# A change to a kernel

A Trainium2 kernel in Tile for eight cores. Each change is traced through the code before it is run; then its result is given, and at the end why.

## The reference

~~~python
import numpy as np
import jax
import jax.numpy as jnp
def _softmax(x, axis=-1):
    return jax.nn.softmax(x, axis=axis)
def _gelu(x):
    return jax.nn.gelu(x, approximate=True)
def _silu(x):
    return jax.nn.silu(x)
def _sigmoid(x):
    return jax.nn.sigmoid(x)
def _layernorm(x, axis=-1, eps=1e-05):
    m = jnp.mean(x, axis=axis, keepdims=True)
    v = jnp.var(x, axis=axis, keepdims=True)
    return (x - m) / jnp.sqrt(v + eps)
def _scatter_add(tgt, idx, src, axis=0):
    return tgt.at[idx].add(src)
def _segment_sum(src, seg, n):
    return jax.ops.segment_sum(src, seg, n)
kernel_name = 'mk_adj_resnorm_d2_adj_r2_957858'
def setup_float32(seed: int=0):
    np.random.seed(seed)
    _w = jnp.asarray
    def _rec_inputs():
        import jax
        import jax.numpy as jnp
        _gk = jax.random.key(0)
        x = -0.000125 + 0.9999 * jax.random.normal(jax.random.fold_in(_gk, 1), (16, 512, 512), jnp.float32)
        _a = jax.random.bernoulli(jax.random.fold_in(_gk, 2), 0.00390625, (16, 512, 512))
        _a = jnp.logical_or(_a, jnp.swapaxes(_a, -1, -2))
        _a = jnp.logical_or(_a, jnp.eye(512, dtype=bool))
        _af = _a.astype(jnp.float32)
        _af = _af * jax.random.uniform(jax.random.fold_in(_gk, 3), (16, 512, 512), jnp.float32, 0.05, 0.999994)
        adj = _af
        return (x, adj)
    x, adj = _rec_inputs()
    def _L0_gnn_setup():
        import jax, jax.numpy as jnp
        import numpy as np
        B, N, H, E = (64, 256, 512, 4)
        BN_EPS = 1e-05
        key = jax.random.key(0)
        ks = jax.random.split(key, 6)
        x = jax.random.normal(ks[0], (B, N, H), dtype=jnp.float32)
        adj = jax.random.uniform(ks[1], (B, N, N), dtype=jnp.float32)
        stdv = 1.0 / np.sqrt(H)
        expert_w = jax.random.uniform(ks[2], (E, H, H), minval=-stdv, maxval=stdv, dtype=jnp.float32)
        r_std = 1.0 / np.sqrt(H)
        router_w = jax.random.uniform(ks[3], (H, E), minval=-r_std, maxval=r_std, dtype=jnp.float32)
        router_b = jax.random.uniform(ks[4], (E,), minval=-r_std, maxval=r_std, dtype=jnp.float32)
        bn_gamma = jnp.ones((E, H), dtype=jnp.float32)
        bn_beta = jnp.zeros((E, H), dtype=jnp.float32)
        return {'x': x, 'adj': adj, 'router_w': router_w, 'router_b': router_b, 'expert_w': expert_w, 'bn_gamma': bn_gamma, 'bn_beta': bn_beta}
    _L0_gnn_all = _L0_gnn_setup()
    _L0_gnn_in = {k: v for k, v in _L0_gnn_all.items() if k in ('router_w', 'router_b', 'expert_w', 'bn_gamma', 'bn_beta')}
    del _L0_gnn_all
    def _L1_gnn_setup():
        import jax, jax.numpy as jnp
        import numpy as np
        NUM_HEADS = 16
        key = jax.random.key(0)
        ks = jax.random.split(key, 7)
        B, N, D = (16, 256, 512)
        return {'x': jax.random.normal(ks[0], (B, N, D), dtype=jnp.float32), 'spatial_encoding': jax.random.normal(ks[1], (B, N, N), dtype=jnp.float32), 'edge_encoding': jax.random.normal(ks[2], (B, N, N), dtype=jnp.float32), 'Wq': jax.random.normal(ks[3], (D, D), dtype=jnp.float32) * D ** (-0.5), 'Wk': jax.random.normal(ks[4], (D, D), dtype=jnp.float32) * D ** (-0.5), 'Wv': jax.random.normal(ks[5], (D, D), dtype=jnp.float32) * D ** (-0.5), 'Wo': jax.random.normal(ks[6], (D, D), dtype=jnp.float32) * D ** (-0.5)}
    _L1_gnn_all = _L1_gnn_setup()
    _L1_gnn_in = {k: v for k, v in _L1_gnn_all.items() if k in ('Wq', 'Wk', 'Wv', 'Wo')}
    del _L1_gnn_all
    return {'x': x, 'adj': adj, 'L0_gnn_router_w': _L0_gnn_in['router_w'], 'L0_gnn_router_b': _L0_gnn_in['router_b'], 'L0_gnn_expert_w': _L0_gnn_in['expert_w'], 'L0_gnn_bn_gamma': _L0_gnn_in['bn_gamma'], 'L0_gnn_bn_beta': _L0_gnn_in['bn_beta'], 'L1_gnn_Wq': _L1_gnn_in['Wq'], 'L1_gnn_Wk': _L1_gnn_in['Wk'], 'L1_gnn_Wv': _L1_gnn_in['Wv'], 'L1_gnn_Wo': _L1_gnn_in['Wo']}
def reference_float32(x, adj, L0_gnn_router_w, L0_gnn_router_b, L0_gnn_expert_w, L0_gnn_bn_gamma, L0_gnn_bn_beta, L1_gnn_Wq, L1_gnn_Wk, L1_gnn_Wv, L1_gnn_Wo):
    import jax
    import jax.numpy as jnp
    def _L0_gnn_ref(x, adj, router_w, router_b, expert_w, bn_gamma, bn_beta):
        import jax, jax.numpy as jnp
        import numpy as np
        B, N, H, E = (64, 256, 512, 4)
        BN_EPS = 1e-05
        scores = x.mean(axis=1) @ router_w + router_b
        top1 = jnp.argmax(scores, axis=-1)
        n_exp = expert_w.shape[0]
        W = expert_w[top1]
        support = jnp.einsum('bnh,bhk->bnk', x, W)
        out = jnp.einsum('bnm,bmk->bnk', adj, support)
        s = jax.ops.segment_sum(out.sum(axis=1), top1, num_segments=n_exp)
        ss = jax.ops.segment_sum((out * out).sum(axis=1), top1, num_segments=n_exp)
        cnt = jax.ops.segment_sum(jnp.ones_like(top1, dtype=out.dtype), top1, num_segments=n_exp) * out.shape[1]
        cnt = jnp.maximum(cnt, 1.0)[:, None]
        mean = s / cnt
        var = ss / cnt - mean * mean
        m = mean[top1][:, None, :]
        inv = jax.lax.rsqrt(var[top1][:, None, :] + BN_EPS)
        y = (out - m) * inv * bn_gamma[top1][:, None, :] + bn_beta[top1][:, None, :]
        return jax.nn.relu(y)
    def _L1_gnn_ref(x, spatial_encoding, edge_encoding, Wq, Wk, Wv, Wo):
        import jax, jax.numpy as jnp
        import numpy as np
        NUM_HEADS = 16
        B, N, D = x.shape
        H = NUM_HEADS
        hd = D // H
        scale = D ** (-0.5)
        def split_heads(t):
            return t.reshape(B, N, H, hd).transpose(0, 2, 1, 3)
        q = split_heads(x @ Wq.T)
        k = split_heads(x @ Wk.T)
        v = split_heads(x @ Wv.T)
        bias = (spatial_encoding + edge_encoding)[:, None]
        a = jnp.einsum('bhnd,bhmd->bhnm', q, k) * scale + bias
        row_nonzero = jnp.any(a != 0, axis=-1, keepdims=True)
        a = jnp.where(row_nonzero, a, -jnp.inf)
        p = jax.nn.softmax(a, axis=-1)
        p = jnp.where(jnp.isnan(p), 0.0, p)
        o = jnp.einsum('bhnm,bhmd->bhnd', p, v)
        o = o.transpose(0, 2, 1, 3).reshape(B, N, D)
        return o @ Wo.T
    x = _layernorm(x + _L0_gnn_ref(x, adj, L0_gnn_router_w, L0_gnn_router_b, L0_gnn_expert_w, L0_gnn_bn_gamma, L0_gnn_bn_beta), axis=-1)
    x = _layernorm(x + _L1_gnn_ref(x, adj, adj, L1_gnn_Wq, L1_gnn_Wk, L1_gnn_Wv, L1_gnn_Wo), axis=-1)
    return x
_drawn_inputs = setup_float32
def setup_float32(seed=0):
    import zlib
    import numpy as np
    out = dict(_drawn_inputs(seed))
    spreads = {'L0_gnn_bn_gamma': (1.0, 0.2), 'L0_gnn_bn_beta': (0.0, 0.1)}
    factors = {'L1_gnn_Wq': 3.478, 'L1_gnn_Wk': 3.484}
    for name, (base, spread) in spreads.items():
        noise = np.random.default_rng([zlib.crc32(name.encode()), seed]).standard_normal(out[name].shape)
        drawn = base * np.exp(spread * noise) if base else spread * noise
        out[name] = jnp.asarray(drawn.astype(out[name].dtype))
    for name, factor in factors.items():
        out[name] = (out[name] * factor).astype(out[name].dtype)
    return out
def setup_inputs():
    return {k: jnp.asarray(v).astype(jnp.bfloat16) for k, v in setup_float32(0).items()}
def reference(**inputs):
    out = reference_float32(**{k: v.astype(jnp.float32) for k, v in inputs.items()})
    return jax.tree.map(lambda v: v.astype(jnp.bfloat16), out)
~~~

## The kernel

This version passes the check below. Parts that the changes do not touch are left out, as marked.

~~~python
import contextlib
from collections import deque
import numpy as np
import concourse.bass as bass
from concourse import mybir
from concourse.kernels.custom_comms.operand import get_peer_info
from concourse.libnrt import ArmIdentity
F32 = mybir.dt.float32
BF16 = mybir.dt.bfloat16
I32 = mybir.dt.int32
AF = mybir.ActivationFunctionType
ALU = mybir.AluOpType
AX = mybir.AxisListType
PE = mybir.EngineType.PE
POOL = mybir.EngineType.Pool
ACT = mybir.EngineType.Activation
DVE = mybir.EngineType.DVE
SP = mybir.EngineType.SP
NB = 2
N = 512
D = 512
T = 4
NE = 4
NH = 16
HD = 32
BN_EPS = 1e-5
LN_EPS = 1e-5
LMID = 10.0
LDEV = 50.0
NG = 2 * T + 3
VMAX = 1e30
ADJ2 = 36.0
QK = 60.0
GROUPS = [list(range(8))]
def input_shard_spec():
    return {
        "x": (("core_a", "core_b", "hbm"), None, None),
        "adj": (("core_a", "core_b", "hbm"), None, None),
    }
def kernel(tc, ins, outs):
# ... lines 41 to 56 left out
    with contextlib.ExitStack() as st:
# ... lines 58 to 65 left out
        def bank(dt=F32):
            return ps[0].tile([128, 512 if dt == F32 else 1024], dt, name="s", tag="s")
        def olbank(dt=F32):
            return po.tile([128, 512 if dt == F32 else 1024], dt, name="ol", tag="ol")
        def fbank():
            return pf.tile([128, 512], F32, name="f", tag="f")
# ... lines 72 to 75 left out
        xn = [wp.tile([128, T, D], BF16, name=f"xn{b}", tag=f"A{b}") for b in range(NB)]
        an = [wp.tile([128, T, N], BF16, name=f"an{b}", tag=f"B{b}") for b in range(NB)]
        identf = cp.tile([128, 128], F32, name="identf")
        self32 = cp.tile([128, 16], F32, name="self32")
        rwb = cp.tile([128, T, NE], BF16, name="rwb")
        rbb = cp.tile([128, NE], BF16, name="rbb")
        gb = cp.tile([32, 128], BF16, name="gb")
        wraw = {}
        def load_w(w):
            wraw[w] = wp.tile([128, T, D], BF16, name=f"raw{w}", tag=f"R{w}")
            nc.sync.dma_start(out=wraw[w][:], in_=ins[f"L1_gnn_{w}"][:, :].rearrange("(t p) h -> p t h", p=128))
        nc.scalar.dma_start(out=identf[:], in_=ident_d[:, :])
        for b in range(NB):
            xv = x[b].rearrange("(t p) d -> p t d", p=128)
            av_ = adj[b].rearrange("(t p) m -> p t m", p=128)
            for dst, src in ((an[b], av_), (xn[b], xv)):
                if b == 0:
                    for i in range(2):
                        nc.sync.dma_start(out=dst[:, 2 * i : 2 * i + 2, :], in_=src[:, 2 * i : 2 * i + 2, :])
                else:
                    nc.sync.dma_start(out=dst[:], in_=src)
        for w in ("Wq", "Wk", "Wv"):
# ... lines 98 to 103 left out
        warm = cp.tile([128, 512], BF16, name="warm")
        nc.vector.memset(warm[:], 0.0)
        def warm_pe(n, mk=fbank, w=None):
            w = mk() if w is None else w
            for _ in range(n):
                nc.tensor.matmul(w[:], lhsT=warm[:, 0:128], rhs=warm[:], start=True, stop=True)
        warm_pe(6)
        ones_f = cp.tile([128, 128], F32, name="ones_f")
        nc.vector.memset(ones_f[:], 1.0)
        ones32 = cp.tile([128, 32], BF16, name="ones32")
        nc.vector.memset(ones32[:], 1.0)
        head32 = cp.tile([128, 32], BF16, name="head32")
# ... lines 116 to 118 left out
        inv_d = cp.tile([128, 1], BF16, name="inv_d")
        nc.vector.memset(inv_d[:], 1.0 / D)
        eps = cp.tile([128, 1], F32, name="eps")
        nc.vector.memset(eps[:], LN_EPS)
        identb = cp.tile([128, 128], BF16, name="identb")
        nc.vector.tensor_copy(identb[:], identf[:])
        rwf = cp.tile([128, T, NE], F32, name="rwf")
        nc.vector.tensor_copy(rwf[:], rwb[:])
        def rsqrt_ln(dst, src):
            nc.scalar.activation(dst, src, AF.Ln, bias=eps[:])
        def rsqrt_exp(dst):
            nc.scalar.activation(dst, dst, AF.Exp, scale=-0.5)
        def rsqrt_eps(dst, src):
            rsqrt_ln(dst, src)
            rsqrt_exp(dst)
        xT = [wp.tile([128, T, N], BF16, name=f"xT{b}", tag=f"X{b}") for b in range(NB)]
        aT = [wp.tile([128, T, N], BF16, name=f"aT{b}", tag=f"D{b}") for b in range(NB)]
        eT = [wp.tile([128, T, N], BF16, name=f"eT{b}") for b in range(NB)]
        oT = [wp.tile([128, T, N], BF16, name=f"oT{b}", tag=f"Z{b}") for b in range(NB)]
        tT = [wp.tile([128, T, N], BF16, name=f"tT{b}", tag=f"F{b}") for b in range(NB)]
        wsel = [wp.tile([128, T, D], BF16, name=f"wsel{b}", tag=f"C{b}") for b in range(NB)]
        ST = cp.tile([128, NB, T, 2], F32, name="ST")
        xs = cp.tile([128, NB, T], F32, name="xs")
        sc = cp.tile([1, NB, NE], F32, name="sc")
        oh1 = cp.tile([1, NB, NE], F32, name="oh1")
        oh = cp.tile([128, NB, NE], F32, name="oh")
        idx = cp.tile([1, NB], I32, name="idx")
        iota = self32[:, 10:14]
        def transpose4(src, outs_, t_outer):
            order = [(t, h) for t in range(T) for h in range(T)] if t_outer else [(t, h) for h in range(T) for t in range(T)]
            for t, h in order:
                nc.tensor.transpose(
                    outs_[h][:, t * 128 : (t + 1) * 128], src[:, t, h * 128 : (h + 1) * 128], identb[:]
                )
        def x_transpose(b):
            tps = [bank(BF16), olbank(BF16), olbank(BF16), bank(BF16)]
            transpose4(xn[b], tps, False)
            for h in range(T):
                nc.scalar.activation(xT[b][:, h, :], tps[h][:, 0:512], AF.Copy, accum_out=xs[:, b, h : h + 1])
        def adj_transpose(b):
            tps = [bank(BF16), olbank(BF16), bank(BF16), olbank(BF16)]
            transpose4(an[b], tps, b == 0)
            for m in range(T):
                if m % 2 and b == 0:
                    nc.scalar.activation(aT[b][:, m, :], tps[m][:, 0:512], AF.Copy)
                else:
                    nc.vector.tensor_copy(aT[b][:, m, :], tps[m][:, 0:512])
        def route(b):
# ... lines 167 to 174 left out
            mx = sp.tile([1, 1], F32, name="mx")
            nc.vector.tensor_reduce(mx[:], sc[:, b, :], axis=AX.X, op=ALU.max)
            pen = sp.tile([1, NE], F32, name="pen")
            nc.vector.tensor_scalar(pen[:], sc[:, b, :], mx[:], 4.0, op0=ALU.is_lt, op1=ALU.mult)
            nc.vector.tensor_tensor(pen[:], pen[:], iota[0:1, :], op=ALU.add)
            mi = sp.tile([1, 1], F32, name="mi")
# ... lines 181 to 189 left out
        def agg(b, hs=range(T), extra_dve=None):
            for h in hs:
                tps = bank()
                for m in range(T):
                    nc.tensor.matmul(
                        tps[:], lhsT=xn[b][:, m, h * 128 : (h + 1) * 128], rhs=aT[b][:, m, :],
                        start=m == 0, stop=m == T - 1,
                    )
                nc.vector.tensor_copy(tT[b][:, h, :], tps[:])
                if extra_dve:
                    extra_dve(h)
        def expert(b, extra_act=None, extra_dve=None):
            for k in range(T):
# ... lines 203 to 208 left out
                bs = sp.tile([128, 6], F32, name="bs")
# ... lines 210 to 216 left out
        rsw = {w: cp.tile([128, T], F32, name=f"rs{w}") for w in ("Wq", "Wk", "Wv")}
        def row_mean(w, t):
            junk = sp.tile([128, D], BF16, name="junk")
            nc.scalar.activation(junk[:], wraw[w][:, t, :], AF.Copy, scale=1.0 / D, accum_out=rsw[w][:, t : t + 1])
        def center(w, t, eng=nc.vector):
            eng.tensor_scalar(wraw[w][:, t, :], wraw[w][:, t, :], rsw[w][:, t : t + 1], None, op0=ALU.subtract)
        goodp = cp.tile([128, NG], F32, name="goodp")
        lacc = cp.tile([128, 256], F32, name="lacc")
        nc.gpsimd.memset(lacc[:], 0.0)
        aq = [wp.tile([128, 7, 1, N], BF16, name=f"aq{b}", tag=["G3", "G2"][b]) for b in range(NB)]
        def adj_square(b):
            for m in range(T):
                nc.gpsimd.tensor_tensor(aq[b][:, m, 0, :], aT[b][:, m, :], aT[b][:, m, :], op=ALU.mult)
        def adj_guard_mm():
            f = bank()
            for b in range(NB):
                for m in range(T):
                    for t in range(T):
                        nc.tensor.matmul(
                            f[:, b * T + t : b * T + t + 1], lhsT=aq[b][:, m, 0, t * 128 : (t + 1) * 128],
                            rhs=ones32[:, 0:1], start=b == 0 and m == 0 and t == 0,
                            stop=b == NB - 1 and m == T - 1 and t == T - 1,
                        )
            return f
        def adj_guard(f):
            arow = cp.tile([128, 2 * T], F32, name="arow")
            nc.vector.tensor_copy(arow[:], f[:, 0 : 2 * T])
            nc.vector.tensor_scalar(goodp[:, 0 : 2 * T], arow[:], ADJ2, None, op0=ALU.is_le)
            nc.vector.scalar_tensor_tensor(
                goodp[:, 0 : 2 * T], arow[:], 0.0, goodp[:, 0 : 2 * T], op0=ALU.is_gt, op1=ALU.mult
            )
        def exp_adj(b):
            for h in range(2):
                nc.scalar.activation(eT[b][:, 2 * h : 2 * h + 2], aT[b][:, 2 * h : 2 * h + 2], AF.Exp, scale=2.0)
# ... lines 251 to 261 left out
        for t in range(T):
            row_mean("Wq", t)
        agg(1, range(0, 2), extra_dve=lambda h: center("Wq", h))
        route(1)
        exp_adj(1)
        agg(1, range(2, 4), extra_dve=lambda h: center("Wq", h))
        for t in range(T):
            row_mean("Wk", t)
        gbT = cp.tile([128, 2, NE, T], F32, name="gbT")
        gsel = cp.tile([128, 2, NB, T], F32, name="gsel")
# ... lines 272 to 276 left out
        ohs = cp.tile([16, NE], F32, name="ohs")
        nc.vector.tensor_scalar(ohs[:], oh[0:16, 0, :], self32[0:16, 8:9], None, op0=ALU.mult)
        nc.vector.scalar_tensor_tensor(ohs[:], oh[0:16, 1, :], self32[0:16, 9:10], ohs[:], op0=ALU.mult, op1=ALU.add)
        oha = cp.tile([128, NE], F32, name="oha")
        with tc.collective(replica_groups=GROUPS, shared_outs=[oha[:]], sems=1) as cc:
            (recv,) = cc.sems
            inc = cc.remote_dma_broadcast_einops(oha[:], ohs[:], remote_sem=recv, repeat="R p f -> S (R p) f")
            cc.wait_inc(recv, inc, acquire=[oha[:]])
        def row_mean_v(k):
            row_mean("Wv", k)
            center("Wv", k, nc.gpsimd)
        expert(0, extra_act=row_mean_v, extra_dve=lambda k: center("Wk", k, nc.gpsimd if k == 3 else nc.vector))
        gps = olbank(BF16)
        nc.tensor.transpose(gps[:, 0:32], gb[:], identb[0:32, 0:32])
        gtmp = [cp.tile([128, 2, T, NE], F32, name=f"gtmp{b}") for b in range(NB)]
        match = cp.tile([128, NB], F32, name="match")
        mtmp = cp.tile([128, NB, NE], F32, name="mtmp")
        cnt = cp.tile([128, NB], F32, name="cnt")
        rcnt = cp.tile([128, NB], F32, name="rcnt")
        selm = cp.tile([128, NB, 8], F32, name="selm")
        def gsel_mul(b):
            nc.vector.tensor_tensor(
                gtmp[b][:], gbT[:].rearrange("p a e t -> p a t e"),
                oh[:, b, :].unsqueeze(1).unsqueeze(1).to_broadcast([128, 2, T, NE]), op=ALU.mult,
            )
        def gsel_sum(b):
            nc.vector.tensor_reduce(gsel[:, :, b, :], gtmp[b][:], axis=AX.X, op=ALU.add)
        def route_jobs(k):
            if k == 0:
                nc.vector.tensor_copy(gbT[:], gps[:, 0:32].rearrange("p (a e t) -> p a e t", a=2, e=NE))
                nc.vector.tensor_tensor(
                    mtmp[:], oh[:], oha[:].unsqueeze(1).to_broadcast([128, NB, NE]), op=ALU.mult
                )
            elif k == 1:
                gsel_mul(0)
                nc.vector.tensor_reduce(match[:], mtmp[:], axis=AX.X, op=ALU.add)
            elif k == 2:
                gsel_mul(1)
                gsel_sum(0)
        def count_jobs():
            cps = olbank()
            nc.tensor.matmul(cps[:, 0:NB], lhsT=ones_f[:], rhs=match[:], start=True, stop=True)
            yield lambda: nc.vector.tensor_scalar(cnt[:], cps[:, 0:NB], 0.125, 1.0 / N, op0=ALU.mult, op1=ALU.max)
            yield lambda: gsel_sum(1)
            yield lambda: nc.vector.reciprocal(rcnt[:], cnt[:])
            yield lambda: nc.vector.tensor_tensor(match[:], match[:], rcnt[:], op=ALU.mult)
            yield lambda: nc.vector.tensor_tensor(
                selm[:], match[:].unsqueeze(2).to_broadcast([128, NB, 8]),
                self32[:, 0:8].unsqueeze(1).to_broadcast([128, NB, 8]), op=ALU.mult,
            )
        expert(1, extra_dve=route_jobs)
        wT = {w: wp.tile([128, T, D], BF16, name=f"wT{w}") for w in ("Wq", "Wk", "Wv", "Wo")}
        def transpose_w(w, act=(1, 3), tiles=range(T), after=lambda: None, late=False):
            evacs = []
            for h in tiles:
# ... lines 332 to 334 left out
                if h in act:
                    evacs.append(lambda h=h, tp=tp: nc.scalar.activation(wT[w][:, h, :], tp[:, 0:512], AF.Copy))
                else:
                    evacs.append(lambda h=h, tp=tp: nc.vector.tensor_copy(wT[w][:, h, :], tp[:, 0:512]))
                if not late:
                    evacs.pop()()
                after()
            return lambda: [evac() for evac in evacs]
        transpose_w("Wo", act=range(T))
        sq = cp.tile([128, NB, T], F32, name="sq")
# ... lines 345 to 348 left out
        stm = cp.tile([16, 128], F32, name="stm")
        nc.vector.tensor_copy(stm[:], sps[0:16, 0:128])
        sta = cp.tile([128, 128], F32, name="sta")
        with tc.collective(replica_groups=GROUPS, shared_outs=[sta[:]], sems=1) as cc:
            (recv,) = cc.sems
            inc = cc.remote_dma_broadcast_einops(sta[:], stm[:], remote_sem=recv, repeat="R p f -> S (R p) f")
            cc.wait_inc(recv, inc, acquire=[sta[:]])
        jobs = deque(count_jobs())
        def next_job():
            if jobs:
                jobs.popleft()()
# ... lines 360 to 366 left out
        m2 = cp.tile([128, NB, T], F32, name="m2")
        mean = cp.tile([128, NB, T], F32, name="mean")
# ... lines 369 to 371 left out
        av = cp.tile([128, NB, T], F32, name="av")
        bv = cp.tile([128, NB, T], F32, name="bv")
        rs = cp.tile([128, NB, T], F32, name="rs")
        rsqrt_eps(rs[:], m2[:])
        nc.vector.tensor_tensor(bv[:], mean[:], gsel[:, 0], op=ALU.mult)
        transpose_w("Wv", act=(), tiles=range(2))
# ... lines 378 to 388 left out
        G = []
        ob = [wp.tile([128, T, D], BF16, name=f"ob{b}", tag=["RWv", "RWo"][b]) for b in range(NB)]
        oTn = [wp.tile([128, T, N], BF16, name=f"oTn{b}", tag=["RWq", "RWk"][b]) for b in range(NB)]
        zT = [wp.tile([128, T, N], BF16, name=f"zT{b}", tag=f"F{b}") for b in range(NB)]
        zs = [wp.tile([128, T, N], BF16, name=f"zs{b}", tag=f"C{b}") for b in range(NB)]
        qT = [wp.tile([128, T, N], BF16, name=f"qT{b}", tag=f"A{b}") for b in range(NB)]
        kT = [wp.tile([128, T, N], BF16, name=f"kT{b}", tag=f"B{b}") for b in range(NB)]
        V = [wp.tile([128, T, D], BF16, name=f"V{b}", tag=f"D{b}") for b in range(NB)]
        rstd = [cp.tile([128, T], F32, name=f"rstd{b}") for b in range(NB)]
        zq = {}
        ys = {}
        def y_tile(b, k):
            y = ys[b, k] = sp.tile([128, N], BF16, name="y", bufs=4)
            nc.scalar.activation(y[:], oT[b][:, k, :], AF.Relu, scale=av[:, b, k : k + 1], bias=bv[:, b, k : k + 1])
        for b in range(NB):
            zq[b] = wp.tile([128, 7, 1, N], BF16, name=f"zq{b}", tag=["G2", "G4"][b])[:, 0:T, 0]
        def y_tile2(b, k, eng):
            y = ys[b, k] = sp.tile([128, N], BF16, name="y", bufs=4)
            eng.tensor_scalar(
                y[:], oT[b][:, k, :], av[:, b, k : k + 1], bv[:, b, k : k + 1], op0=ALU.mult, op1=ALU.add
            )
            eng.tensor_scalar_max(y[:], y[:], 0.0)
        def z_tile(b, k, eng, eng2):
            eng.tensor_tensor(zT[b][:, k, :], ys.pop((b, k))[:], xT[b][:, k, :], op=ALU.add)
            if eng2 is not None:
                eng2.tensor_tensor(zq[b][:, k, :], zT[b][:, k, :], zT[b][:, k, :], op=ALU.mult)
        def stats_mm(b, f, ks=range(T), first=True, last=True):
            for k in ks:
                for t in range(T):
                    for i, src in enumerate((zT[b], zq[b])):
                        nc.tensor.matmul(
                            f[:, 2 * t + i : 2 * t + i + 1], lhsT=src[:, k, t * 128 : (t + 1) * 128],
                            rhs=inv_d[:], start=first and k == ks[0] and t == 0 and i == 0,
                            stop=last and k == ks[-1] and t == T - 1 and i == 1,
                        )
        mzs, vzs = {}, {}
        mhalf = cp.tile([128, T], F32, name="mhalf")
        nc.gpsimd.memset(mhalf[:], -0.5)
        def stats_dve(b, f):
            mz = f[:, 0 : 2 * T].rearrange("p (t i) -> p t i", i=2)
            mc = mzs[b] = cp.tile([128, T], F32, name=f"mz{b}")
            nc.vector.tensor_copy(mc[:], mz[:, :, 0])
            vz = vzs[b] = cp.tile([128, T], F32, name=f"vz{b}")
            nc.vector.tensor_tensor(vz[:], mz[:, :, 0], mc[:], op=ALU.mult)
            nc.vector.tensor_tensor(vz[:], mz[:, :, 1], vz[:], op=ALU.subtract)
        rbc = [wp.tile([128, N], F32, name=f"rbc{b}")[:] for b in range(NB)]
        ksq = wp.tile([128, T, N], BF16, name="ksq", tag="F0")
        qsq = wp.tile([128, T, N], BF16, name="qsq", tag="X0")
        qk_max = cp.tile([128, 2], F32, name="qk_max")
        def qk_square(d, w):
            src, dst = (qT, qsq) if w == "Wq" else (kT, ksq)
            nc.gpsimd.tensor_tensor(dst[:, d, :], src[1][:, d, :], src[1][:, d, :], op=ALU.mult)
        def qk_norms(w, f):
            src = qsq if w == "Wq" else ksq
            if w == "Wq":
                warm_pe(2, w=f)
            for d in range(T):
                nc.tensor.matmul(f[32 * d : 32 * d + 32, :], lhsT=head32[:], rhs=src[:, d, :], start=True, stop=True)
        def qk_norm_max(w, f):
            i = int(w == "Wq")
            nc.vector.tensor_reduce(qk_max[:, i : i + 1], f[:], axis=AX.X, op=ALU.max)
        def bcast_mm(b, f, ts=range(T)):
            for t in ts:
                nc.tensor.transpose(
                    f[:, t * 128 : (t + 1) * 128], rstd[b][:, t : t + 1].to_broadcast([128, 128]), identf[:]
                )
        def bcast_post(b, f):
            nc.vector.tensor_copy(rbc[b], f[:])
        def zscale(b):
            for k in range(T):
                nc.gpsimd.tensor_tensor(zs[b][:, k, :], zT[b][:, k, :], rbc[b], op=ALU.mult)
        def qk_mm(b, d, w, f):
            for h in range(T):
                nc.tensor.matmul(
                    f[:], lhsT=wT[w][:, h, d * 128 : (d + 1) * 128], rhs=zT[b][:, h, :], start=h == 0, stop=h == T - 1
                )
        def qk_post(b, d, w, f, rb=None, n=slice(0, N)):
            dst = qT if w == "Wq" else kT
            nc.vector.tensor_tensor(dst[b][:, d, n], f[:, n], (rbc[b] if rb is None else rb)[:, n], op=ALU.mult)
        def v_mm(b, t, f, hs=range(T)):
            for h in hs:
                nc.tensor.matmul(
                    f[:], lhsT=zT[b][:, h, t * 128 : (t + 1) * 128], rhs=wT["Wv"][:, h, :], start=h == 0, stop=h == T - 1
                )
        def v_post(b, t, f):
            nc.vector.tensor_scalar(V[b][:, t, :], f[:], rstd[b][:, t : t + 1], None, op0=ALU.mult)
        def wo_mm(b, t, f, ds=range(T), first=True, last=True):
            for d in ds:
                nc.tensor.matmul(
                    f[:], lhsT=oTn[b][:, d, t * 128 : (t + 1) * 128], rhs=wT["Wo"][:, d, :],
                    start=first and d == ds[0], stop=False if not last else d == ds[-1],
                )
        def res_mm(b, t, f):
            for k in range(T):
                nc.tensor.matmul(
                    f[:, k * 128 : (k + 1) * 128], lhsT=zs[b][:, k, t * 128 : (t + 1) * 128], rhs=identb[:],
                    start=k == 0, stop=False,
                )
        lnv = {}
        mvs = cp.tile([128, NB * T, 3], F32, name="mvs")
        def ln_copy(b, t, f):
            z2 = sp.tile([128, D], BF16, name="z2", bufs=4)
            lnv[b, t] = z2, mvs[:, b * T + t]
            nc.vector.tensor_copy(z2[:], f[:])
        def ln_stats(b, t, src=None):
            z2, mvt = lnv[b, t]
            bs = sp.tile([128, 6], F32, name="lbs")
            nc.vector.bn_stats(bs[:], z2[:])
            nc.vector.bn_aggr(mvt[:, 0:2], bs[:])
        def ln_act(b, t):
            mvt = lnv[b, t][1]
            rsqrt_eps(mvt[:, 2:3], mvt[:, 1:2])
        def ln_out(b, t, eng, cols=slice(0, D), pop=True):
            z2, mvt = lnv.pop((b, t)) if pop else lnv[b, t]
            eng.tensor_scalar(
                ob[b][:, t, cols], z2[:, cols], mvt[:, 0:1], mvt[:, 2:3], op0=ALU.subtract, op1=ALU.mult
            )
        outv = out[:, :, :].rearrange("(r b) (t p) c -> b p r t c", b=NB, p=128)
        def root_wait(arm, which, cc, recv):
            base = arm.logical - arm.logical % 8
            total = 0
            for s in range(1, 8):
                total += get_peer_info(pa_of[base + s], pa_of[base]).peer_dma_mask.bit_count()
            cc.wait_inc(recv, total * len(which), acquire=[G[i][:] for i in which])
        def send(i, cc, recv, wait=False):
            g = G[i]
            b, t0, nt, cols = chunks[i]
            for arm in tc.SwitchCoreId([POOL], n=128):
                r = arm.logical % 8
                root = pa_of[arm.logical - r]
                if r == 0:
                    cc.wait_entry_barrier(synchronizes=[g[:]])
                    if wait:
                        root_wait(arm, [i], cc, recv)
                else:
                    info = get_peer_info(arm.pa, root)
                    dst, src = g[:, r - 1], ob[b][:, t0 : t0 + nt, cols]
                    if nt > 1:
                        dst, src = dst.rearrange("p t c -> p (t c)"), src.rearrange("p t c -> p (t c)")
                    else:
                        dst, src = dst[:, 0], src[:, 0]
                    cc.remote_dma(
                        dst, src, remote_sem=recv, pid=info.peer_pid, routing_id=info.peer_routing_id,
                        dma_engine_mask=info.peer_dma_mask,
                    )
            nc.sync.dma_start(
                out=outv[b, :, 0, t0 : t0 + nt, cols], in_=ob[b][:, t0 : t0 + nt, cols], cond=pid == 0
            )
        def receive(which, cc, recv):
            for arm in tc.SwitchCoreId([POOL], n=128):
                if arm.logical % 8 == 0:
                    root_wait(arm, which, cc, recv)
            store(which)
        def store(which):
            for i in which:
                b, t0, nt, cols = chunks[i]
                for t in range(nt):
                    nc.sync.dma_start(out=outv[b, :, 1:8, t0 + t, cols], in_=G[i][:, :, t], cond=pid == 0)
        plan, early, dve_jobs, act_jobs, rx_jobs = {}, {}, {}, {}, {}
        def run_pe(g):
            if g not in plan:
                warm_pe(2)
            for mm, post, mk in plan.pop(g, []):
                f = mk()
                mm(f)
                early.setdefault(g, []).append(lambda post=post, f=f: post(f, g))
        def run(jobs, g):
            for fn in jobs.pop(g, []):
                fn()
        def unit(g, mm, post, mk=fbank):
            plan.setdefault(g, []).append((mm, post, mk))
        def qk_unit(g, b, d, w, mk=fbank):
            unit(g, lambda f: qk_mm(b, d, w, f), lambda f, g: qk_post(b, d, w, f), mk)
        def v_unit(g, b, t, mk=fbank):
            unit(g, lambda f: v_mm(b, t, f), lambda f, g: v_post(b, t, f), mk)
        def act_rsqrt(g, dst, src):
            act_jobs.setdefault((g, 0), []).append(lambda: rsqrt_ln(dst, src))
            act_jobs.setdefault((g, 1), []).append(lambda: rsqrt_exp(dst))
        def wo_unit(g, b, t):
            def mm(f):
                res_mm(b, t, f)
                wo_mm(b, t, f, first=False)
            def post(f, g):
                ln_copy(b, t, f)
                done = g + 2
                if g == 30:
                    done = g + 1
                    ln_stats(b, t)
                else:
                    dve_jobs.setdefault(g, []).append(lambda: ln_stats(b, t))
                mvt = lnv[b, t][1]
                if b:
                    act_rsqrt(done, mvt[:, 2:3], mvt[:, 1:2])
                elif t % 2:
                    pair = mvs[:, t - 1 : t + 1]
                    act_rsqrt(g + 2, pair[:, :, 2:3], pair[:, :, 1:2])
                else:
                    return
                def finish():
                    if b == 0:
                        ln_out(b, t - 1, nc.vector)
                    ln_out(b, t, nc.vector)
                    cc = opened[0]
                    for i, (cb, t0, nt, _) in enumerate(chunks):
                        if (cb, t0 + nt - 1) == (b, t):
                            send(i, cc, cc.sems[i], wait=i == 0)
                            if i == 0:
                                rx_jobs.setdefault(g + 5, []).append(lambda: store([0]))
                                continue
                            rx_jobs.setdefault({23: 27, 26: 30}.get(g, len(groups) + (g == 30)), []).append(lambda i=i: receive([i], cc, cc.sems[i]))
                dve_jobs.setdefault(done, []).append(finish)
            unit(g, mm, post)
        groups = []
        for q in range(T):
            for n0 in (0, 256):
                for m0 in (0, 2):
                    groups.append((0, n0, 256, q, range(m0, m0 + 2)))
        for n0, nw in ((0, 256), (256, 128), (384, 128)):
            for q in range(T):
                for m0 in range(0, T, 512 // nw):
                    groups.append((1, n0, nw, q, range(m0, m0 + 512 // nw)))
        pool_steps = range(18, 30)
        pool_steps2 = (20, 22, 24, 26)
        p2s, ols = {}, {}
        def scores(g):
            b, n0, nw, q, ms = groups[g]
            pair = ps[1].tile([128, 2, 512], F32, name="s2")
            tiles = [pair[:, 0], pair[:, 1], bank()[:], bank()[:]]
            for i, m in enumerate(ms):
                for j in range(4):
                    nc.tensor.matmul(
                        tiles[j][:, i * nw : (i + 1) * nw],
                        lhsT=kT[b][32 * j : 32 * j + 32, q, m * 128 : (m + 1) * 128],
                        rhs=qT[b][32 * j : 32 * j + 32, q, n0 : n0 + nw],
                        start=True, stop=True,
                    )
            return pair[:], tiles[2], tiles[3]
        def probs(g, tiles):
            b, n0, nw, q, ms = groups[g]
            nm = len(ms)
            p = pp.tile([128, 4, nm, nw], BF16, name="p", bufs=2)
            p2 = pp.tile([128, 4, nm, nw], BF16, name="p2", bufs=4)
            for e, j in enumerate((1, 2, 3)):
                if e:
                    dst, src = p[:, j], tiles[e].rearrange("p (a n) -> p a n", a=nm)
                else:
                    dst, src = p[:, 0:2].rearrange("p h a n -> p h (a n)"), tiles[0]
                nc.scalar.activation(dst, src, AF.Exp, scale=float(D) ** -0.5)
                if j % 2:
                    shared = g in (pool_steps if j == 3 else pool_steps2)
                    step = nm // 2 if shared else 2
                    for i in range(0, nm, step):
                        (nc.gpsimd if shared and i else nc.vector).tensor_tensor(
                            p2[:, j - 1 : j + 1, i : i + step], p[:, j - 1 : j + 1, i : i + step],
                            eT[b][:, ms[0] + i : ms[0] + i + step, n0 : n0 + nw]
                            .unsqueeze(1).to_broadcast([128, 2, step, nw]),
                            op=ALU.mult,
                        )
                run(act_jobs, (g, e))
                if j == 1:
                    run(early, g)
            p2s[g] = p2
        def pv(g):
            b, n0, nw, q, ms = groups[g]
            if ms[0] == 0:
                ols[b, n0, q] = olbank()
            ol = ols[b, n0, q]
            p2 = p2s.pop(g)
            for i, m in enumerate(ms):
                for j in range(4):
                    h = 4 * q + j
                    nc.tensor.matmul(
                        ol[32 * j : 32 * j + 32, 0:nw], lhsT=V[b][:, m, h * 32 : h * 32 + 32], rhs=p2[:, j, i, :],
                        start=m == 0, stop=False,
                    )
                for j in range(4):
                    nc.tensor.matmul(
                        ol[32 * j : 32 * j + 32, nw : 2 * nw], lhsT=ones32[:], rhs=p2[:, j, i, :],
                        start=False, stop=m == T - 1,
                    )
        def ends_block(g):
            return 0 <= g and groups[g][4][-1] == T - 1
        lns = {}
        def norm_ln(g):
            b, n0, nw, q, ms = groups[g]
            ol = ols[b, n0, q]
            ln = sp.tile([128, nw], F32, name="ln", bufs=4)[:]
            lns[g] = ln, sp.tile([128, nw], F32, name="lr", bufs=3)
            nc.scalar.activation(ln, ol[:, nw : 2 * nw], AF.Ln, scale=float(np.exp(-LMID)))
        def norm_exp(g):
            ln, lr = lns[g]
            nc.scalar.activation(lr[:], ln, AF.Exp, scale=-1.0)
        def norm_mul(g):
            b, n0, nw, q, ms = groups[g]
            ol = ols.pop((b, n0, q))
            ln, lr = lns.pop(g)
            nc.vector.scalar_tensor_tensor(
                oTn[b][:, q, n0 : n0 + nw], ol[:, 0:nw], float(np.exp(-LMID)), lr[:], op0=ALU.mult, op1=ALU.mult
            )
            if b == 0:
                nc.gpsimd.tensor_tensor(lacc[:, 0:nw], lacc[:, 0:nw], lr[:], op=ALU.add)
        flag = cp.tile([1, NG], F32, name="flag")
        flags = cp.tile([1, 8, NG], F32, name="flags")
        nbad = cp.tile([1, 1], I32, name="nbad")
        lmx = cp.tile([128, 3], F32, name="lmx")
        def flag_check():
            nc.vector.tensor_tensor(lmx[:, 1:2], qk_max[:, 0:1], qk_max[:, 1:2], op=ALU.mult)
            nc.vector.tensor_reduce(lmx[:, 2:3], mvs[:, 0:T, 1], axis=AX.X, op=ALU.add)
            for i, bound in ((0, np.exp(LDEV)), (1, QK**2 * D), (2, VMAX)):
                nc.vector.tensor_scalar(
                    goodp[:, NG - 3 + i : NG - 2 + i], lmx[:, i : i + 1], float(bound), None, op0=ALU.is_le
                )
        def flag_mm(f):
            warm_pe(3, w=f)
            nc.tensor.matmul(f[0:1, 0 : NG], lhsT=ones_f[:, 0:1], rhs=goodp[:], start=True, stop=True)
        def flag_post(f):
            nc.vector.tensor_copy(flag[:], f[0:1, 0 : NG])
            flag_inc.append(flag_bcast(opened[0]))
        flag_inc = []
        def flag_bcast(cc):
            return cc.remote_dma_broadcast_einops(
                flags[:], flag[:], remote_sem=cc.sems[len(G)], repeat="R p f -> S p R f"
            )
        def flag_recv(cc, inc):
            cc.wait_inc(cc.sems[len(G)], inc, acquire=[flags[:]])
            total = sp.tile([1, 1], F32, name="total")
            nc.vector.tensor_reduce(total[:], flags[:].rearrange("p r f -> p (r f)"), axis=AX.X, op=ALU.add)
            nc.vector.tensor_scalar(nbad[:], total[:], -1.0, 8.0 * 128 * (NG), op0=ALU.mult, op1=ALU.add)
        def slow_path():
            scale = float(D) ** -0.5
            for b in range(NB):
                ad = wp.tile([128, T, N], BF16, name=f"ad{b}", tag=f"eT{b}")
                nc.sync.dma_start(out=ad[:], in_=adj[b].rearrange("(t p) m -> p t m", p=128))
                for t in range(T):
                    rows = slice(t * 128, (t + 1) * 128)
                    for q in range(T):
                        ol = olbank()
                        for j in range(4):
                            h = 4 * q + j
                            sps_ = bank()
                            nc.tensor.matmul(
                                sps_[:], lhsT=qT[b][32 * j : 32 * j + 32, q, rows], rhs=kT[b][32 * j : 32 * j + 32, q, :],
                                start=True, stop=True,
                            )
                            a = sp.tile([128, N], F32, name="slow_a", bufs=1)
                            nc.vector.scalar_tensor_tensor(
                                a[:], sps_[:], 0.5 * scale, ad[:, t, :], op0=ALU.mult, op1=ALU.add
                            )
                            mm = sp.tile([128, 4], F32, name="slow_m")
                            nc.vector.tensor_reduce(mm[:, 0:1], a[:], axis=AX.X, op=ALU.max)
                            nc.vector.tensor_reduce(mm[:, 1:2], a[:], axis=AX.X, op=ALU.min)
                            nc.vector.tensor_scalar(mm[:, 2:3], mm[:, 0:1], 0.0, None, op0=ALU.is_gt)
                            nc.vector.scalar_tensor_tensor(
                                mm[:, 2:3], mm[:, 1:2], 0.0, mm[:, 2:3], op0=ALU.is_lt, op1=ALU.max
                            )
                            nc.vector.tensor_scalar(mm[:, 1:2], mm[:, 0:1], -2.0, None, op0=ALU.mult)
                            nc.scalar.activation(a[:], a[:], AF.Exp, scale=2.0, bias=mm[:, 1:2], accum_out=mm[:, 3:4])
                            nc.vector.reciprocal(mm[:, 3:4], mm[:, 3:4])
                            nc.vector.tensor_tensor(mm[:, 3:4], mm[:, 3:4], mm[:, 2:3], op=ALU.mult)
                            pn = sp.tile([128, N], BF16, name="slow_p", tag="y", bufs=4)
                            nc.vector.tensor_scalar(pn[:], a[:], mm[:, 3:4], None, op0=ALU.mult)
                            pt = bank(BF16)
                            for m in range(T):
                                nc.tensor.transpose(
                                    pt[:, m * 128 : (m + 1) * 128], pn[:, m * 128 : (m + 1) * 128], identb[:]
                                )
                            pT = sp.tile([128, N], BF16, name="slow_pT", tag="junk")
                            nc.scalar.activation(pT[:], pt[:, 0:512], AF.Copy)
                            for m in range(T):
                                nc.tensor.matmul(
                                    ol[32 * j : 32 * j + 32, 0:128], lhsT=V[b][:, m, h * 32 : h * 32 + 32],
                                    rhs=pT[:, m * 128 : (m + 1) * 128], start=m == 0, stop=m == T - 1,
                                )
                        nc.vector.tensor_copy(oTn[b][:, q, rows], ol[:, 0:128])
                for t in range(T):
                    f = fbank()
# ... lines 765 to 769 left out
                    ln_out(b, t, nc.vector)
            with tc.collective(replica_groups=GROUPS, shared_outs=[g[:] for g in G], sems=1) as cc:
                for i in range(len(G)):
                    send(i, cc, cc.sems[0])
                receive(range(len(G)), cc, cc.sems[0])
        col = contextlib.ExitStack()
        opened = []
# ... lines 777 to 780 left out
        def kq0_mm(k):
            for w, dst in (("Wk", fk), ("Wq", fq)):
                nc.tensor.matmul(dst[:], lhsT=wT[w][:, k, 0:128], rhs=zT[0][:, k, :], start=k == 3, stop=k == 2)
# ... lines 784 to 800 left out
        stats_dve(0, f)
        rsqrt_eps(rstd[0][:], vzs[0][:])
        y_tile(1, 2)
        fv0 = bank()
# ... lines 805 to 824 left out
        qk_post(0, 1, "Wk", fk1)
        early[0] = [lambda: qk_post(0, 0, "Wq", fq, n=hi)]
        y_tile2(1, 3, nc.gpsimd)
        for k in range(T):
            z_tile(1, k, nc.gpsimd, nc.gpsimd)
        zscale(0)
        def stats_post(f, g):
            stats_dve(1, f)
            nc.gpsimd.tensor_scalar(rstd[1][:], vzs[1][:], LN_EPS, None, op0=ALU.add)
            nc.gpsimd.tensor_tensor(rstd[1][:], rstd[1][:], mhalf[:], op=ALU.pow)
# ... lines 835 to 839 left out
        qk_unit(5, 0, 2, "Wq")
        unit(6, lambda f: stats_mm(1, f), stats_post, bank)
        qk_unit(6, 0, 3, "Wk")
        unit(8, lambda f: bcast_mm(1, f), lambda f, g: bcast_post(1, f), bank)
        qk_unit(8, 0, 3, "Wq")
        dve_jobs[9] = [lambda: zscale(1)]
        for g, t in ((7, 0), (9, 1), (17, 2), (18, 3)):
            v_unit(g, 1, t)
        for i, g in enumerate((*range(10, 17), 19)):
            d, w = i // 2, ("Wk", "Wq")[i % 2]
            qk_unit(g, 1, d, w)
            dve_jobs.setdefault(g, []).append(lambda d=d, w=w: qk_square(d, w))
        for g, w in ((24, "Wk"), (25, "Wq")):
            unit(g, lambda f, w=w: qk_norms(w, f), lambda f, g, w=w: qk_norm_max(w, f))
        dve_jobs.setdefault(19, []).append(
            lambda: nc.vector.tensor_reduce(lmx[:, 0:1], lacc[:], axis=AX.X, op=ALU.max)
        )
        early[27] = [flag_check]
        unit(28, flag_mm, lambda f, g: flag_post(f))
        for g, b, t in ((20, 0, 0), (21, 0, 1), (22, 0, 2), (23, 0, 3), (26, 1, 0), (27, 1, 1), (30, 1, 2)):
            wo_unit(g, b, t)
        pv_steps = {g: (g - 3,) if g > 2 else () for g in range(24)}
        pv_steps[24] = (21, 22)
        last = len(groups) - 1
        for g in range(last + 1):
            if g == 10:
                for i, (_, _, nt, cols) in enumerate(chunks):
                    G.append(wp.tile([128, 7, nt, cols.stop - cols.start], BF16, name=f"G{i}"))
                cc = col.enter_context(
                    tc.collective(
                        replica_groups=GROUPS, shared_outs=[*(g_[:] for g_ in G), flags[:]], sems=len(G) + 1,
                        alternate_barrier_sems=True,
                    )
                )
                opened.append(cc)
            tiles = scores(g) if g else s0
            ended = None
            for i in pv_steps.get(g, (g - 2,) if g >= 2 else ()):
                pv(i)
                if ends_block(i):
                    ended = i
                    act_jobs.setdefault((g, 1), []).append(lambda: norm_ln(ended))
                    act_jobs.setdefault((g, 2), []).append(lambda: norm_exp(ended))
            run_pe(g)
            probs(g, tiles)
            if ended is not None:
                norm_mul(ended)
            run(dve_jobs, g)
            run(rx_jobs, g)
        pv(last - 1)
        norm_ln(last - 1)
        norm_exp(last - 1)
        run(act_jobs, (last + 1, 0))
        run(act_jobs, (last + 1, 1))
        norm_mul(last - 1)
        run(rx_jobs, last + 1)
        run(dve_jobs, last + 1)
        tail = bank()
        res_mm(1, 3, tail)
# ... lines 899 to 907 left out
        ln_act(1, 3)
        run(rx_jobs, last + 2)
        assert not plan and not early and not act_jobs and not dve_jobs and not rx_jobs
        for i in (5, 6):
            ln_out(1, 3, nc.vector, chunks[i][3], pop=False)
            send(i, cc, cc.sems[i])
        flag_recv(cc, flag_inc[0])
        for i in (5, 6):
            receive([i], cc, cc.sems[i])
        col.close()
        ms.close()
# ... lines 919 to 922 left out
~~~

## The check

Each version is built for the chip and then run in the instruction-level simulator with its race detector on. The run must end, and the outputs must be finite and agree with the reference within bounds. A version can fail by a data race, a semaphore race, a deadlock, NaN or inf, wrong values, a read of memory that it has not written, or a refusal by the build. The simulator fills memory that was never written with NaN and refuses most reads of bytes that still belong to an earlier tile. Tile gives a tile its slot at its first write; tiles of one tag take their slots in the order in which the code first writes them, while other ready work may be reordered; a deadlock over slots is found when the kernel is built.

## Change 1, to the kernel above

~~~diff
--- before.py
+++ after.py
@@ -595,8 +595,8 @@
                             if i == 0:
                                 rx_jobs.setdefault(g + 5, []).append(lambda: store([0]))
                                 continue
-                            rx_jobs.setdefault({23: 27, 26: 30}.get(g, len(groups) + (g == 30)), []).append(lambda i=i: receive([i], cc, cc.sems[i]))
-                dve_jobs.setdefault(done, []).append(finish)
+                            rx_jobs.setdefault({23: 27, 26: 30, 27: 30}.get(g, len(groups)), []).append(lambda i=i: receive([i], cc, cc.sems[i]))
+                (early if g == 30 else dve_jobs).setdefault(done, []).append(finish)
             unit(g, mm, post)
         groups = []
         for q in range(T):
~~~

### Trace

1. The diff, hunk by hunk.
 - First line: the dictionary that selects the `rx_jobs` step gains `27: 30`, and the default loses `+ (g == 30)`. It moves when `receive([i], cc, cc.sems[i])` is issued (Pool waits on a collective semaphore, then stores from `G[i]`).
 - Second line: for `g == 30`, `finish` goes into `early[done]` instead of `dve_jobs[done]`. It moves `ln_out` (writes `ob[1]`, reads `z2` and `mvs`) and the `send` for the chunk that ends there.
 - No tile shape, tag, bank or semaphore count changes.

2. The group numbers are counted first. For b = 0: 4 q × 2 n0 × 2 m0 = 16 groups, 0 to 15. For b = 1, nw = 256 gives 4 × 2 = 8 (16 to 23), and the two nw = 128 blocks give 4 each (24 to 27, 28 to 31). So `len(groups)` is 32 and `last` is 31.

3. Receive for g = 27, unit (1, 1). Its `post` sets `done = 29`, so `finish` runs from `dve_jobs[29]` and files the receive under `rx_jobs[30]` instead of 32. Is key 30 still to come? In the loop, `run(rx_jobs, 30)` comes after `run(dve_jobs, 29)`, so the job is consumed.
 Could the root's earlier Pool wait hang? It needs the peers' `remote_dma` of that chunk, which peers issue in their own step 29. The root's flag broadcast comes from `flag_post`, the step 28 post, so the Pool code has issued it before the wait. Nothing printed makes a peer's step 29 send need root work from step 30 or later. This closes on `{23: 27, 26: 30, 27: 30}` with `done = g + 2`.

4. Receive for g = 30. It was filed under 33 and is now under 32. `finish` now runs inside `probs(31)`, before the tail's `run(rx_jobs, last + 1)`, so key 32 is drained there. `run(rx_jobs, last + 2)` then finds nothing, and `jobs.pop(g, [])` tolerates that. The assert on `rx_jobs` holds.

5. Is `early[31]` ever run? `post` for g = 30 runs from `early[30]` inside `probs(30)` and adds `early[31]`. `probs(31)` reaches `if j == 1: run(early, g)`. `run_pe(31)` finds no plan and only warms. So `finish` runs, and the assert on `early` holds.

6. Where inside `probs(31)` does it run, relative to the value it reads? For (1, 2), `post` runs `ln_stats(1, 2)` at once, with `done = 31`, then, as `b` is 1, `act_rsqrt(31, mvt[:, 2:3], mvt[:, 1:2])`. That files two jobs:
 - `act_jobs.setdefault((g, 0), []).append(lambda: rsqrt_ln(dst, src))` under (31, 0);
 - `act_jobs.setdefault((g, 1), []).append(lambda: rsqrt_exp(dst))` under (31, 1).

7. `probs(31)` by hand over `enumerate((1, 2, 3))`:
 - e = 0, j = 1: the probability work, then `run(act_jobs, (31, 0))` issues Ln into `mvt[:, 2:3]`. Then `run(early, 31)` issues `ln_out(1, 2, nc.vector)`, which multiplies by `mvt[:, 2:3]`, and the `send` of the finished chunk.
 - e = 1, j = 2: `run(act_jobs, (31, 1))` issues `Exp` with `scale=-0.5` into `mvt[:, 2:3]`.
 - e = 2, j = 3: nothing further touches that column.
 In code order, `ln_out` stands between the two halves of the rsqrt.

8. Does dependency tracking repair that? Tile derives its waits from the order in which the code makes the accesses: `ln_out` waits for the Ln write, and the Exp write waits for the `ln_out` read. So the access is ordered, with no race, and the bytes are written. The value read is ln(var + eps), not (var + eps)^(-1/2). Before the change, `run(dve_jobs, 31)` came after all of `probs(31)`, hence after e = 1.

9. Does anything rewrite `ob[1][:, 2]` later? The tail calls `ln_out(1, 3, ...)` only, and `lnv.pop` removed the (1, 2) entry. `slow_path` does rewrite `ob`, but it belongs to the flag's fallback; part of it and the lines that enter it are left out. The flag bounds in `flag_check` use `mvs[:, 0:T, 1]`, `lmx` and `qk_max`, none of which sees the wrong column, so the change gives no cause for that fallback.

10. Size of the error: 128 rows of the second batch entry on each core are scaled by ln(var) instead of 1/sqrt(var). At var = 1 the factors are 0 and 1; at var = 2 they are 0.69 and 0.71, a near match only by chance, and the variance differs by row. The log of a positive number is finite, so NaN does not arise.

11. Weighing: the receive moves close. The early `finish` consumes the rsqrt halfway, on every schedule, with orderly accesses and finite data. The forecast is finite wrong rows for b = 1, t = 2, caught by the comparison with the reference.

Verdict before the run: it gives wrong values (chance of passing: 3 in 100).

### Result

The version gave wrong values.

~~~text
AssertionError: relative error 2.918742e-01 > 2e-2
assert 0.2918741838162904 < 0.02
~~~

## Trying a fix

Steps 6 to 8 hold: for g = 30, `ln_out` in `early[31]` reads column 2 before `rsqrt_exp` from `(31, 1)`. The comparison reports 0.2918741838163904 against 0.02. The repair must issue both halves before `early[31]`; filing both under `(31, 0)` does so and keeps the early `finish`.

~~~diff
--- before.py
+++ after.py
@@ -578,5 +578,7 @@
                     dve_jobs.setdefault(g, []).append(lambda: ln_stats(b, t))
                 mvt = lnv[b, t][1]
-                if b:
+                if g == 30:
+                    act_jobs.setdefault((done, 0), []).append(lambda: rsqrt_eps(mvt[:, 2:3], mvt[:, 1:2]))
+                elif b:
                     act_rsqrt(done, mvt[:, 2:3], mvt[:, 1:2])
                 elif t % 2:
~~~

In `probs(31)`, `(31, 0)` now issues Ln and Exp before `early[31]` issues `ln_out`, so the column holds the finished rsqrt. The other printed units still run `finish` from `dve_jobs`, after both halves. No tile or count is added. The remaining risk is that the earlier sends and receives hide a collective fault behind the wrong values; the waits are tied to buffers, so this looks small. Chance of passing: 90 in 100.

The patched version passed the check.

The run confirms that with Ln and Exp both issued before `early[31]` the values agree and that the moved receives pass with it; the patched version was not run on a chip. The patch cures the fault and keeps both moves of the change. It gives up only the split of this one inverse root, whose `Exp` now comes before the e = 1 probabilities. No other printed unit files `finish` under `early`. The try before the run misquotes one digit of the error: the message gives 0.2918741838162904.

## Why change 1 failed

The rule comes from the code and from Tile: conflicting accesses are ordered as the code writes them, so a read written between the two halves of a computation is kept there, and the late `Exp` waits for it. Before the change, `run(dve_jobs, g)` came after all of `probs(31)`, hence after both halves. A chip would be harmed too: the instructions themselves compute the wrong factor.

The trace in hindsight. The trace's forecast was right, and by the real cause. Steps 6 and 7 decided it: the two keys `(31, 0)` and `(31, 1)` with `run(early, g)` between them. Step 8 gave the right reason why no race is reported.

Step 1, "Pool waits on a collective semaphore", and step 3, "the root's earlier Pool wait", are false. `root_wait` calls `cc.wait_inc` without `block_collective`, so the call itself executes nothing on Pool; this core's later accesses to `G[i]` wait. Step 3's conclusion stands.

The counts recompute: 32 groups, and the receive keys move from 32 to 30 and from 33 to 32. Steps 3 and 4 rest on `chunks`, and step 9 partly on tail lines, that are left out. The patched version settles that the moved receives pass the simulator's check.

To carry over. When a consumer is moved to an earlier hook of a software-pipelined step, list every sub-step that produces its operand and check that the last one is issued before the new hook; Tile orders conflicting accesses as written, so an early read yields a half-finished value without a race report.
